# A change to a kernel

A Trainium2 kernel in Tile. Each change is traced through the code before it is run; then its result is given, and at the end why.

## The kernel

This version passes the check below. Parts that the changes do not touch are left out, as marked.

~~~python
import math
from contextlib import ExitStack
import concourse.bass as bass
import concourse.tile as tile
from concourse import mybir
from concourse.masks import make_causal_mask, make_identity
from concourse._compat import with_exitstack
F32 = mybir.dt.float32
BF16 = mybir.dt.bfloat16
I32 = mybir.dt.int32
U32 = mybir.dt.uint32
AF = mybir.ActivationFunctionType
ALU = mybir.AluOpType
AX = mybir.AxisListType
PSUM = bass.MemoryType.PSUM
P = 128
D = 256
# ... lines 18 to 22 left out
CAP = 640
@with_exitstack
def kernel_body(ctx: ExitStack, tc: tile.TileContext, a: dict, out: bass.AP):
    nc = tc.nc
    B = a["x"].shape[0]
    NT = B * P
    HALF = NT // 2
    const = ctx.enter_context(tc.tile_pool(name="const", bufs=1))
    xpool = ctx.enter_context(tc.tile_pool(name="xpool", bufs=1))
    wp = ctx.enter_context(tc.tile_pool(name="weights", bufs=1))
    small = ctx.enter_context(tc.tile_pool(name="small", bufs=4))
    def load(pool, shape, src, name, dtype=F32, eng=None):
        t = pool.tile(shape, dtype, name=name)
        (eng or nc.sync).dma_start(t, src)
        return t
    x_t = []
    x_t.append(load(xpool, [P, D], a["x"][0], "x_0"))
    layer0 = ctx.enter_context(ExitStack())
    mw = layer0.enter_context(tc.tile_pool(name="moe_w", bufs=2, side="right"))
    w0 = layer0.enter_context(tc.tile_pool(name="w0", bufs=1, side="right"))
    attn = ctx.enter_context(ExitStack())
    cpool = attn.enter_context(tc.tile_pool(name="ctxpool", bufs=1))
    prep = ctx.enter_context(ExitStack())
    pw0 = prep.enter_context(tc.tile_pool(name="prep", bufs=1))
    w0f = load(pw0, [P, 4, 2, D], a["w0"].rearrange("(c p) w o -> p w c o", p=P), "w0f")
    for b in range(1, B):
# ... lines 49 to 79 stand in the diff
    nc.vector.tensor_copy(identb, ident)
    ones = const.tile([P, P], F32, name="ones")
    nc.gpsimd.memset(ones, 1.0)
    nhalf = const.tile([P, 1], F32, name="nhalf")
    nc.gpsimd.memset(nhalf, -0.5)
    causal = const.tile([P, P], F32, name="causal")
    make_causal_mask(nc, causal, mask_val=NEG)
    caus = const.tile([P, P], BF16, name="caus")
    nc.vector.tensor_copy(caus, causal)
    causT = const.tile([P, P], BF16, name="causT")
    ones16 = const.tile([P, 2, 32], F32, name="ones16")
    ones8 = const.tile([P, 4, 32], F32, name="ones8")
    for t, per in ((ones16, 2), (ones8, 4)):
        nc.gpsimd.memset(t, 0.0)
        for i in range(per):
            nc.gpsimd.memset(t[:, i, i * 32 // per : (i + 1) * 32 // per], 1.0)
    pick = const.tile([P, 4, P], BF16, name="pick")
    nc.vector.tensor_copy(pick, hm[:, 6:10].unsqueeze(2).to_broadcast([P, 4, P]))
    above = const.tile([P, P], BF16, name="above")
    nc.gpsimd.memset(above, 1.0)
    nc.gpsimd.affine_select(
        above, above, pattern=[[1, P]], compare_op=ALU.is_gt, fill=0.0, base=0, channel_multiplier=-1
    )
    onesb = const.tile([P, P], BF16, name="onesb")
    nc.gpsimd.memset(onesb, 1.0)
    iota8 = const.tile([P, 8], F32, name="iota8")
    nc.gpsimd.iota(iota8, [[1, 8]], base=0, channel_multiplier=0, allow_small_or_imprecise_dtypes=True)
    gv = const.tile([P, B, 8], F32, name="gv")
    oh = const.tile([P, B, 2, 8], F32, name="oh")
    place = const.tile([P, B, 2], U32, name="place")
    free = [const.tile([P, 8], F32, name=f"free_{n}") for n in range(2)]
    nc.gpsimd.memset(free[0], 0.0)
    xs = tc.dram_tile([8 * CAP + 8 * NT, D], F32, name="xs")
# ... lines 113 to 121 left out
    def normalised(dst, src):
        st = small.tile([P, 6], F32, name="st")
# ... lines 124 to 128 left out
        nc.vector.tensor_scalar(dst, src, mv[:, 0:1], rstd, ALU.subtract, ALU.mult)
    evacuations = [0]
    def evacuate(dst, src):
        evacuations[0] += 1
        if evacuations[0] % 2:
            nc.vector.tensor_copy(dst, src)
        else:
            nc.scalar.copy(dst, src)
    def mm(*args, **kw):
        tc.keep_in_program_order(nc.tensor.matmul(*args, **kw))
    def turned(out, src, identity):
        tc.keep_in_program_order(nc.tensor.transpose(out, src, identity))
    def score_pools(st, pairs, singles, ahead=4):
        return dict(
            st=st.enter_context(tc.tile_pool(name="ps_st", bufs=pairs, space=PSUM)),
            o=st.enter_context(tc.tile_pool(name="ps_o", bufs=1, space=PSUM)),
            m=st.enter_context(tc.tile_pool(name="ps_m", bufs=singles, space=PSUM)),
            w=st.enter_context(tc.tile_pool(name="att_w", bufs=2)),
            q=st.enter_context(tc.tile_pool(name="att_q", bufs=ahead)),
            v=st.enter_context(tc.tile_pool(name="att_v", bufs=1)),
            p=st.enter_context(tc.tile_pool(name="att_p", bufs=5)),
        )
    def by_beats(H, lag, score, jobs):
        ends = [n for n, _ in jobs]
        for n in range(min(ends), (B - 1) * H + max(ends) + 1):
            s, t, v = (divmod(n - d, H) if 0 <= n - d < B * H else None for d in (0, lag, lag + 2))
            score["beat"](s, t)
            if v:
                score["sums"](*v)
            for at, job in jobs:
                b, rest = divmod(n - at, H)
                if rest == 0 and 0 <= b < B:
                    job(b)
    def head_columns(pool, keys, heads, name):
        hd = 32 * 4 * (2 if keys == 1 else 1) // heads
        per = 32 // hd
        tiles = []
        for n in range(4):
            t = pool.tile([P, heads // per * keys, per * (32 + hd)], F32, name=f"{name}_{n}")
            nc.gpsimd.memset(t, 0.0)
            tiles.append(t)
# ... lines 170 to 172 left out
    def max_columns(pool, name):
        tiles = []
        for n in range(2):
            t = pool.tile([P, 2, P], BF16, name=f"{name}_{n}")
            nc.gpsimd.memset(t, 0.0)
            tiles.append(t)
        return tiles
    def turned_maxima(pl, nm, parts, per):
        at = parts.rearrange("p c (g n) -> p c g n", g=4)
        rest = nm
        for t in range(3):
            part = at[:, :, :, 4 * t : 4 * t + per]
            nc.vector.tensor_copy(part, rest)
            if t < 2:
                left = pl["w"].tile([P, 2, 4, per], F32, name=f"left{t}")
                nc.vector.tensor_tensor(left, rest, part, ALU.subtract)
                rest = left
        pt = pl["m"].tile([P, 2, P], BF16, name="ps_m")
        for c in range(2):
            turned(pt[:, c, :], parts[:, c, :], identb)
        nmT = pl["w"].tile([P, 2, P], BF16, name="nmT")
        nc.scalar.copy(nmT, pt)
        return nmT
    def divided(pl, o):
        r = pl["w"].tile([P, D], F32, name="r")
        nc.scalar.activation(r, o[:, 1, :], AF.Ln)
        nc.scalar.activation(r, r, AF.Exp, scale=-1.0)
        oT = pl["w"].tile([P, 2, P], F32, name="oT")
        nc.vector.tensor_tensor(oT.rearrange("p c q -> p (c q)"), o[:, 0, :], r, ALU.mult)
        return oT
    def rows_of(g):
        return slice(32 * g, 32 * g + 32)
    def causal_scores(pl, kept, scale=1.0):
        def beat(s, t):
            if t:
                zt, gt = kept[t[0]], 2 * t[1]
                pt = pl["st"].tile([P, 2, 2, 2, P], F32, name="ps_st")
# ... lines 210 to 213 left out
                ps = pl["st"].tile([P, 2, 2, 2, P], F32, name="ps_st")
            for on, dst, mask in ((t, t and pt, causT), (s, s and ps, caus)):
                if on:
                    for g in range(2):
                        mm(
                            dst[:, g].rearrange("p c i t -> p (c i) t"), lhsT=identb,
                            rhs=mask.unsqueeze(1).to_broadcast([P, 4, P]), start=True, stop=False,
                        )
            if t:
                for i in range(2):
                    for g in range(2):
                        mm(
# ... lines 226 to 228 left out
            for c in range(2):
                if t:
                    for g in range(2):
                        mm(
# ... lines 233 to 235 left out
                if s:
                    for i in range(2):
                        for g in range(2):
                            mm(
# ... lines 240 to 242 left out
            if s:
                nc.vector.tensor_reduce(
                    zs["nm"].rearrange("p c g n -> p g c n")[:, gs : gs + 2], ps, AX.X, ALU.max, negate=True
                )
            if t:
                pT = pl["p"].tile([P, 2, 2, 2, P], F32, name="pT")
                nc.scalar.activation(pT, pt, AF.Exp, scale=scale)
                zt.setdefault("pT", []).append(pT)
        def sums(b, i):
            z = kept[b]
            if i == 0:
                z["o"] = pl["o"].tile([P, 2, D], F32, name="ps_o")
            o = z["o"]
            for c in range(2):
                for g in range(4):
                    mm(
# ... lines 259 to 261 left out
            for g in range(4):
                mm(
# ... lines 264 to 266 left out
        return dict(beat=beat, sums=sums)
    def cross_scores(pl, heads, kept):
# ... lines 269 to 274 left out
                pt = pl["st"].tile([P, 2, 2, D], F32, name="ps_st")
# ... lines 276 to 280 left out
                ps = pl["st"].tile([P, 2, 2, D], F32, name="ps_st")
# ... lines 282 to 308 left out
        def sums(b, u):
# ... lines 310 to 315 left out
            first, last = u == 0, u == heads // 2 - 1
# ... lines 317 to 330 left out
            t=st.enter_context(tc.tile_pool(name="ps_t", bufs=2, space=PSUM)),
            o=st.enter_context(tc.tile_pool(name="ps_o", bufs=1, space=PSUM)),
# ... lines 333 to 338 left out
        ps = pl["m"].tile([P, 2, P], F32, name="ps_m")
# ... lines 340 to 343 left out
        tiles = []
# ... lines 345 to 360 left out
    def cross_heads(pl, heads, q, k, v, masked=None):
# ... lines 362 to 366 left out
        first = True
        for j in range(per):
            for g in range(4):
                h = g * per + j
                rows = slice(32 * g, 32 * g + 32)
                ps = pl["s"].tile([P, 2, D], F32, name="ps_s")
                pr = pl["p"].tile([P, 2, D], F32, name="pr")
# ... lines 374 to 389 left out
                for qc in range(2):
                    nc.scalar.activation(
                        pr[:, qc, :], src[:, qc, :], AF.Exp, bias=nm[:, qc, h : h + 1], scale=sign,
                        accum_out=l[:, qc, h : h + 1],
# ... lines 394 to 399 left out
                for kc in range(2):
# ... lines 401 to 404 left out
                    first = False
# ... lines 406 to 442 left out
    ps = pprep.tile([P, 4], F32, name="ps_prep")
    nc.tensor.matmul(ps, lhsT=ones, rhs=asum, start=True, stop=True)
# ... lines 445 to 464 left out
    bias = w0.tile([P, 2, D], F32, name="bias")
# ... lines 466 to 471 left out
    some = const.tile([P, 2], F32, name="some")
# ... lines 473 to 487 left out
    with ExitStack() as st:
# ... lines 489 to 503 left out
        def turned_integers(qb, tag):
# ... lines 505 to 507 left out
            qT = pl["w"].tile([P, 2, P], BF16, name=f"qT_{tag}")
# ... lines 509 to 513 left out
        def step(b):
# ... lines 515 to 522 left out
            sv = small.tile([P, 1], F32, name="sv")
            nc.vector.tensor_mul(sv, isx, wmean[:, 2:3])
            kept[b] = xqT, row, sv
        def project(b):
            xqT, row, sv = kept[b]
# ... lines 528 to 562 left out
        def finish(b):
            oqT, so = kept.pop(b)
            po = pl["m"].tile([P, D], F32, name="ps_m")
            for c in range(2):
                mm(po, lhsT=oqT[:, c, :], rhs=wout[:, c, :], start=(c == 0), stop=(c == 1))
            xn = pl["w"].tile([P, D], F32, name="xn")
            nc.vector.scalar_tensor_tensor(xn, po, so, x_t[b], ALU.mult, ALU.add)
            normalised(x_t[b], xn)
# ... lines 571 to 583 left out
    def gate_turn(pl, b):
# ... lines 585 to 587 left out
        xT = pl["w"].tile([P, 2, P], F32, name="gate_xT")
        nc.scalar.copy(xT, pt)
        gates[b] = xT
    def gate(pl, b):
        xT = gates[b]
        pg = pl["m"].tile([P, 8], F32, name="ps_m")
# ... lines 594 to 598 left out
        nc.vector.tensor_reduce(gm, gw, AX.X, ALU.max, negate=True)
        gs = small.tile([P, 1], F32, name="gs")
        nc.scalar.activation(gw, gw, AF.Exp, bias=gm, accum_out=gs)
# ... lines 602 to 614 left out
    def places(pl, b):
# ... lines 616 to 619 left out
        at = small.tile([P, 8], F32, name="at")
# ... lines 621 to 624 left out
        pf = small.tile([P, 2], F32, name="place_f")
        nc.vector.tensor_reduce(pf, own_at, AX.X, ALU.add)
        past = small.tile([P, 2], F32, name="past")
        nc.vector.tensor_scalar(past, gf, float(NT - CAP), float(8 * CAP), ALU.mult, ALU.add)
        nc.vector.scalar_tensor_tensor(past, pf, float(CAP), past, ALU.is_ge, ALU.mult)
        nc.vector.scalar_tensor_tensor(pf, gf, float(CAP), pf, ALU.mult, ALU.add)
        nc.vector.tensor_tensor(place[:, b, :], pf, past, ALU.add)
        for n in range(2):
            nc.gpsimd.indirect_dma_start(
                out=xs[:, :], out_offset=bass.IndirectOffsetOnAxis(ap=place[:, b, n : n + 1], axis=0), in_=x_t[b],
                in_offset=None,
            )
    def cross_finish(pl, b, oT):
        po = pl["m"].tile([P, D], F32, name="ps_m")
        mm(po, lhsT=xw[:, 5, :], rhs=oT.rearrange("p c q -> p (c q)"), start=True, stop=True)
        xn = pl["w"].tile([P, D], F32, name="xn")
        nc.vector.scalar_tensor_tensor(xn, po, xb[:, 4:5], x_t[b], ALU.add, ALU.add)
        normalised(x_t[b], xn)
    def rope_cross_plain(st):
# ... lines 644 to 647 left out
        def side(b, n, src):
            pab = pl["m"].tile([P, 2, D], F32, name="ps_m")
            for i in range(2):
                mm(pab[:, i, :], lhsT=xw[:, 2 * n + i, :], rhs=src, start=True, stop=True)
            return rotated(pl, pab, n, "wq"[n])
        def queries(b):
            q = side(b, 0, x_t[b])
# ... lines 655 to 660 left out
        def values(b):
            pv = pl["m"].tile([P, 2, P], F32, name="ps_m")
            for kc in range(2):
                mm(pv[:, kc, :], lhsT=ctx_t[b][:, kc * P : (kc + 1) * P], rhs=xw[:, 4, :], start=True, stop=True)
            v = kept[b]["v"] = v8[b % 4]
            nc.vector.tensor_tensor(
                own_columns(v, 8), pv.rearrange("p c (g i d) -> p (c g) i d", g=4, i=4),
                bv2.rearrange("p (g i d) -> p g i d", g=8, i=4), ALU.add,
# ... lines 669 to 673 left out
        def finish(b):
            cross_finish(pl, b, kept.pop(b))
        by_beats(
            8, 10, cross_scores(pl, 16, kept),
            [(19, divide), (9, maxima), (-6, queries), (-5, keys), (4, values), (21, finish),
             (22, lambda b: gate_turn(pl, b)), (23, lambda b: gate(pl, b)), (24, lambda b: places(pl, b))],
        )
    def rope_cross_masked(st):
        pl = attention_pools(st)
        v8 = padded(pl["v"], 16, "v8")
        for b in range(B):
            rot = []
            for n, src in ((0, x_t[b]), (1, ctx_t[b])):
                pab = pl["m"].tile([P, 2, D], F32, name="ps_m")
                nc.tensor.matmul(pab[:, 0, :], lhsT=xw[:, 2 * n, :], rhs=src, start=True, stop=True)
                nc.tensor.matmul(pab[:, 1, :], lhsT=xw[:, 2 * n + 1, :], rhs=src, start=True, stop=True)
                rot.append(rotated(pl, pab, n, "w"))
# ... lines 691 to 694 left out
            for kc in range(2):
                nc.tensor.matmul(
                    pv[:, kc, :], lhsT=ctx_t[b][:, kc * P : (kc + 1) * P], rhs=xw[:, 4, :], start=True, stop=True
                )
            vn = pl["w"].tile([P, 2, P], F32, name="v")
            nc.vector.tensor_tensor(vn, pv, bv2.rearrange("p (c d) -> p c d", c=2), ALU.add)
# ... lines 701 to 706 left out
    taken_out = nc.values_load(n_out[0:1, 0:1], min_val=0, max_val=D * D)
    with tc.If(taken_out == 0) as cmp:
        with ExitStack() as st:
            rope_cross_plain(st)
    with cmp.Else():
        with ExitStack() as st:
            rope_cross_masked(st)
    def experts_by_place():
        with ExitStack() as st:
            hp = st.enter_context(tc.tile_pool(name="moe_h", bufs=2))
            ps_h = st.enter_context(tc.tile_pool(name="ps_h", bufs=2, space=PSUM))
            ps_x = st.enter_context(tc.tile_pool(name="ps_x", bufs=2, space=PSUM))
            ps_e = st.enter_context(tc.tile_pool(name="ps_e", bufs=2, space=PSUM))
            C = CAP // P
            H = CAP // 2
            for e in range(8):
                w1, w2, w3 = load_expert(e)
                xe = hp.tile([P, C, D], F32, name="xe")
                nc.sync.dma_start(xe, xs[e * CAP : (e + 1) * CAP, :].rearrange("(c p) d -> p c d", p=P))
                xT = hp.tile([P, 2, CAP], F32, name="xeT")
                for c0 in range(0, C, 2):
                    n = min(2, C - c0)
                    ps = ps_x.tile([P, 2, 2, P], F32, name="ps_x")
                    for c in range(n):
                        for h in range(2):
                            nc.tensor.transpose(ps[:, h, c, :], xe[:, c0 + c, h * P : (h + 1) * P], ident)
                    nc.vector.tensor_copy(
                        xT[:, :, c0 * P : (c0 + n) * P].rearrange("p h (c t) -> p h c t", c=n), ps[:, :, 0:n, :]
                    )
                h1 = hp.tile([P, 4, CAP], F32, name="h1")
                h2 = hp.tile([P, 4, CAP], F32, name="h2")
                for w, src, dst, parts, layer in ((w1, xT, h1, 2, 0), (w2, h1, h2, 4, 1)):
                    for hc in range(4):
                        ps = ps_h.tile([P, 2, 512], F32, name="ps_h")
# ... lines 741 to 746 left out
                        nc.scalar.activation(
                            dst[:, hc, :].rearrange("p (n t) -> p n t", n=2), ps[:, :, 0:H], AF.Gelu,
                            bias=b12[:, layer, e, hc : hc + 1],
                        )
                ye = hp.tile([P, C, D], F32, name="ye")
# ... lines 752 to 759 left out
    def experts_on_all():
        with ExitStack() as st:
            sp = st.enter_context(tc.tile_pool(name="moe_s", bufs=1))
            hp = st.enter_context(tc.tile_pool(name="moe_h", bufs=2))
            ps_h = st.enter_context(tc.tile_pool(name="ps_h", bufs=4, space=PSUM))
            ps_e = st.enter_context(tc.tile_pool(name="ps_e", bufs=3, space=PSUM))
            xT = sp.tile([P, 2, NT], F32, name="xT")
            for b in range(B):
                ps = ps_e.tile([P, 2, P], F32, name="ps_e")
                for c in range(2):
                    nc.tensor.transpose(ps[:, c, :], x_t[b][:, c * P : (c + 1) * P], ident)
                evacuate(xT[:, :, b * P : (b + 1) * P], ps)
            comb = sp.tile([P, B, 8], F32, name="comb")
            com1 = sp.tile([P, B, 8], F32, name="com1")
            for n, t in ((0, comb), (1, com1)):
                nc.vector.tensor_tensor(t, oh[:, :, n, :], gv[:, :, n : n + 1].to_broadcast([P, B, 8]), ALU.mult)
# ... lines 776 to 780 left out
            TB = min(512, NT)
            for e in range(8):
                w1, w2, w3 = load_expert(e)
                for tb in range(NT // TB):
                    cols = slice(tb * TB, (tb + 1) * TB)
                    h1 = hp.tile([P, 4, TB], F32, name="h1")
                    h2 = hp.tile([P, 4, TB], F32, name="h2")
                    for w, src, dst, parts, layer in ((w1, xT[:, :, cols], h1, 2, 0), (w2, h1, h2, 4, 1)):
                        for hc in range(4):
                            ps = ps_h.tile([P, TB], F32, name="ps_h")
# ... lines 791 to 795 left out
                            nc.scalar.activation(dst[:, hc, :], ps, AF.Gelu, bias=b12[:, layer, e, hc : hc + 1])
                    for s in range(TB // P):
                        b = tb * (TB // P) + s
# ... lines 799 to 803 left out
                        ye = hp.tile([P, D], F32, name="ye")
                        nc.vector.tensor_add(ye, ps, b3[:, e, :])
                        nc.vector.scalar_tensor_tensor(x_t[b], ye, comb[:, b, e : e + 1], x_t[b], ALU.mult, ALU.add)
    most1 = const.tile([P, 1], F32, name="most1")
    nc.vector.tensor_reduce(most1, free[B % 2], AX.X, ALU.max)
    most_i = const.tile([P, 1], I32, name="most_i")
    nc.vector.tensor_copy(most_i, most1)
    fullest = nc.values_load(most_i[0:1, 0:1], min_val=0, max_val=NT)
    with tc.If(fullest <= CAP) as cmp:
        experts_by_place()
    with cmp.Else():
        experts_on_all()
    layer0.close()
    fw = ctx.enter_context(tc.tile_pool(name="ffn_w", bufs=1, side="right"))
    fdn = load(fw, [P, 2, 512], a["f_downT"].rearrange("(c p) e -> p c e", p=P), "fdn")
    fup = load(fw, [P, 4, D], a["f_up"].rearrange("(c p) h -> p c h", p=P), "fup")
    fgw = load(fw, [P, 2, 1024], a["f_gate_w"].rearrange("(c p) i -> p c i", p=P), "fgw")
    fuw = load(fw, [P, 2, 1024], a["f_up_w"].rearrange("(c p) i -> p c i", p=P), "fuw")
    fdw = load(fw, [P, 8, D], a["f_down_w"].rearrange("(c p) h -> p c h", p=P), "fdw")
    with ExitStack() as st:
        pl = score_pools(st, 2, 3, 6)
        v16 = head_columns(pl["v"], 1, 16, "v16")
        nmx = max_columns(pl["v"], "nmx")
# ... lines 827 to 833 stand in the diff
            ye = []
            for n in range(2):
                y = pl["q"].tile([P, D], F32, name=f"y{n}")
                nc.gpsimd.indirect_dma_start(
                    out=y, out_offset=None, in_=ys[:, :],
                    in_offset=bass.IndirectOffsetOnAxis(ap=place[:, b, n : n + 1], axis=0),
                )
                ye.append(y)
            kept[b] = ye
        def combine(b):
            for n, y in enumerate(kept[b]):
                nc.vector.scalar_tensor_tensor(x_t[b], y, gv[:, b, n : n + 1], x_t[b], ALU.mult, ALU.add)
            normalised(x_t[b], x_t[b])
        def latent_turn(b):
            pt = pl["m"].tile([P, 2, P], F32, name="ps_m")
            for c in range(2):
                turned(pt[:, c, :], x_t[b][:, c * P : (c + 1) * P], ident)
            xTb = pl["w"].tile([P, 2, P], F32, name="xTb")
            nc.vector.tensor_copy(xTb, pt)
            qz = pl["q"].tile([P, 2, 2, P], F32, name="qz")
            for i in range(2):
                nc.scalar.activation(qz[:, :, i, :], pt, AF.Copy, scale=hm[:, i : i + 1])
            if b == 0:
                tc.keep_in_program_order(nc.scalar.preload_act_table_set("natural_log_exp_and_others"))
            kept[b] = qz, xTb
        def latent(b):
            qz, xTb = kept[b]
            pc = pl["m"].tile([P, 64], F32, name="ps_m")
            for c in range(2):
                mm(pc, lhsT=xTb[:, c, :], rhs=w1d[:, c, :], start=(c == 0), stop=(c == 1))
# ... lines 864 to 868 left out
        def latent_keys(b):
            qz, ckv = kept[b]
            pt = pl["m"].tile([64, P], F32, name="ps_m")
            turned(pt, ckv, ident)
            ckvT = pl["w"].tile([64, P], F32, name="ckvT")
            nc.scalar.copy(ckvT, pt)
            kept[b] = qz, ckvT
        def operands(b):
            qz, ckvT = kept[b]
            pkv = pl["m"].tile([P, 2, D], F32, name="ps_m")
            for oc in range(2):
                cols = slice(oc * P, (oc + 1) * P)
                mm(pkv[:, 0, cols], lhsT=absT[:, cols], rhs=ckvT, start=True, stop=True)
            mm(pkv[:, 1, :], lhsT=ckvT, rhs=w1uv, start=True, stop=True)
# ... lines 883 to 885 left out
            nc.scalar.copy(own_columns(v, 16), pkv[:, 1, :].rearrange("p (g i d) -> p g i d", g=8, i=2))
# ... lines 887 to 891 left out
        def finish(b):
            oT = kept.pop(b)
            po = pl["m"].tile([P, D], F32, name="ps_m")
            for c in range(2):
                mm(po, lhsT=oT[:, c, :], rhs=w1o[:, c, :], start=(c == 0), stop=(c == 1))
            xn = pl["w"].tile([P, D], F32, name="xn")
            nc.vector.tensor_add(xn, x_t[b], po)
            normalised(x_t[b], xn)
        by_beats(
            2, 3, causal_scores(pl, kept),
            [(6, divide), (2, maxima), (7, finish), (-2, operands), (-3, latent_keys), (-4, latent), (-5, latent_turn),
             (-6, combine), (-8, fetch)],
        )
    with ExitStack() as st:
# ... lines 906 to 908 left out
        kept = {}
        def queries(b):
            z = pl["q"].tile([P, 2, D], F32, name="z")
            for i in range(2):
                nc.gpsimd.tensor_scalar_mul(z[:, i, :], x_t[b], hm[:, i : i + 1])
            kept[b] = dict(qz=z, k=ctx_t[b])
        def values(b):
            pv = pl["m"].tile([P, 2, P], F32, name="ps_m")
            for c in range(2):
                turned(pv[:, c, :], ctx_t[b][:, c * P : (c + 1) * P], ident)
            v = kept[b]["v"] = v16[b % 4]
            nc.scalar.copy(own_columns(v, 16), pv.rearrange("p c (g i d) -> p (c g) i d", g=4, i=2))
        def maxima(b):
            kept[b]["nmT"] = turned_maxima(pl, kept[b]["nm"], nmx[b % 2], 2)
        def finish(b):
            oT = divided(pl, kept.pop(b)["o"])
            xn = pl["w"].tile([P, D], F32, name="xn")
            nc.vector.tensor_add(xn, x_t[b], oT.rearrange("p c q -> p (c q)"))
            normalised(x_t[b], xn)
        by_beats(4, 6, cross_scores(pl, 8, kept), [(11, finish), (5, maxima), (0, values), (-2, queries)])
# ... lines 929 to 1065 stand in the diff
    row = np.arange(P)
    c = row % 8
    mate = row + np.where(c < 2, 2, np.where(c < 4, -2, 0))
    theta = np.float32(1.0) / np.float32(10000.0) ** (np.arange(0, 4, 2, dtype=np.float32) / np.float32(4))
    angle = np.arange(D, dtype=np.float32)[None, :] * theta[c % 2][:, None]
    turn = (c < 4)[:, None]
    sign = np.where(c < 2, -1.0, 1.0).astype(np.float32)[:, None]
    rope = np.stack([np.where(turn, np.cos(angle), 1.0), np.where(turn, sign * np.sin(angle), 0.0)], 1)
    masks = [((row % 32) // 16 == j) * 0.25 for j in range(2)]
    masks += [((row % 32) // 8 == j) / math.sqrt(8.0) for j in range(4)]
    masks += [((row % 32 < 12) & (row % 4 == j)) * 1.0 for j in range(4)]
    wq, wk, wv, wo = (i[f"L0_xattn_w{n}"] for n in "qkvo")
    bq, bk, bo = (i[f"L0_xattn_b{n}"] for n in "qko")
    mask = i["mask_1x1x2048x2048_if1"][0, 0]
    return {
        "x": i["x"],
        "ctx": i["ctx_2048"],
        "mask": mask,
        "maskT": mask.T,
        "head_masks": np.stack(masks, 1).astype(np.float32),
        "head_columns": np.stack([np.tile(m * 4.0, 2) for m in masks[:2]]).astype(np.float32),
        "rope": rope.astype(np.float32),
        "w0": np.stack([i[f"L0_attn_w_{n}"].T for n in "qkvo"], 1),
        "xw": np.stack([wq.T, wq[mate].T, wk.T, wk[mate].T, wv.T, wo.T], 1),
        "xb": np.stack([bq, bq[mate], bk, bk[mate], bo], 1),
        "bv2": np.concatenate([i["L0_xattn_bv"]] * 2),
        "wg": i["L0_ffn_Wg"],
        "bg": i["L0_ffn_bg"],
# ... lines 1094 to 1096 left out
        "b12": np.stack([i[f"L0_ffn_b{n}"].reshape(8, 4, P).transpose(2, 0, 1) for n in (1, 2)], 1),
        "b3": i["L0_ffn_b3"],
        "l1_wqT": i["L1_attn_W_q"].T,
        "l1_wuk": i["L1_attn_W_uk"],
        "l1_wdT": i["L1_attn_Wd_kv"].T,
        "l1_wuvT": i["L1_attn_W_uv"].T,
        "l1_woT": i["L1_attn_W_o"].T,
# ... lines 1104 to 1106 left out
        "f_keys": i["L1_ffn_keys"],
        "f_downT": i["L1_ffn_down_embed"].T,
# ... lines 1109 to 1113 left out
def kernel(**inputs):
# ... lines 1115 to 1119 left out
    for name, v in layouts(inputs).items():
        v = np.ascontiguousarray(v)
        arrays[f"in_{name}_dram"] = v
        args[name] = nc.dram_tensor(
# ... lines 1124 to 1131 left out
~~~

## The check

Each version is built for the chip and then run in the instruction-level simulator with its race detector on. The run must end, and the outputs must be finite and agree with the reference within bounds. A version can fail by a data race, a semaphore race, a deadlock, NaN or inf, wrong values, a read of memory that it has not written, or a refusal by the build. The simulator fills memory that was never written with NaN and refuses most reads of bytes that still belong to an earlier tile. Tile gives a tile its slot at its first write; tiles of one tag take their slots in the order in which the code first writes them, while other ready work may be reordered; a deadlock over slots is found when the kernel is built. The race detector takes semaphore waits and drains, with what follows from them, as order. Queue order serves between TensorE's matmuls and transposes, except in the row-tile case below; on another engine it does not order a compute instruction's write after an earlier compute instruction's read, whatever the distance. It also counts as data races, when nothing orders them, two engines on one PSUM bank and 32-partition quadrant, reads included; two matmuls from different row tiles of one tiling mode into one bank and quadrant; and two Pool instructions in which different Q7 cores both read or both write the same 16 partitions, the cores being counted from each operand's start partition. A wait on an engine's compute instruction covers its earlier compute instructions. Most reads of SBUF or PSUM bytes last written under another tensor's name are refused, padding included.

## Change 1, to the kernel above

~~~diff
--- before.py
+++ after.py
@@ -49,31 +49,33 @@
         x_t.append(load(xpool, [P, D], a["x"][b], f"x_{b}"))
     hm = load(const, [P, 10], a["head_masks"], "hm")
     hcols = load(pw0, [P, 2, D], a["head_columns"].partition_broadcast(P), "hcols")
-    xw = load(wp, [P, 6, P], a["xw"], "xw", eng=nc.gpsimd)
-    xb = load(wp, [P, 5], a["xb"], "xb", eng=nc.gpsimd)
-    bv2 = load(wp, [P, D], a["bv2"].partition_broadcast(P), "bv2", eng=nc.gpsimd)
-    rope = load(wp, [P, 2, D], a["rope"], "rope", eng=nc.gpsimd)
+    xw = load(cpool, [P, 6, P], a["xw"], "xw", eng=nc.gpsimd)
+    xb = load(cpool, [P, 5], a["xb"], "xb", eng=nc.gpsimd)
+    bv2 = load(cpool, [P, D], a["bv2"].partition_broadcast(P), "bv2", eng=nc.gpsimd)
+    rope = load(cpool, [P, 2, D], a["rope"], "rope", eng=nc.gpsimd)
     mk_i = load(pw0, [P, 2, D], a["mask"].rearrange("(c p) k -> p c k", p=P), "mk_i", I32, nc.gpsimd)
     mkT_i = load(pw0, [P, 2, D], a["maskT"].rearrange("(c p) q -> p c q", p=P), "mkT_i", I32, nc.gpsimd)
     ctx_t = [load(cpool, [P, D], a["ctx"][b], f"ctx_{b}", eng=nc.gpsimd) for b in range(B)]
-    wg = load(wp, [P, 2, 8], a["wg"].rearrange("(c p) n -> p c n", p=P), "wg", eng=nc.gpsimd)
-    bg = load(wp, [P, 8], a["bg"].partition_broadcast(P), "bg", eng=nc.gpsimd)
-    b12 = load(wp, [P, 2, 8, 4], a["b12"], "b12", eng=nc.gpsimd)
+    wg = load(cpool, [P, 2, 8], a["wg"].rearrange("(c p) n -> p c n", p=P), "wg", eng=nc.gpsimd)
+    bg = load(cpool, [P, 8], a["bg"].partition_broadcast(P), "bg", eng=nc.gpsimd)
+    b12 = load(cpool, [P, 2, 8, 4], a["b12"], "b12", eng=nc.gpsimd)
     b3 = load(w0, [P, 8, D], a["b3"].rearrange("e d -> (e d)").partition_broadcast(P).rearrange("p (e d) -> p e d", e=8), "b3", eng=nc.gpsimd)
     def load_expert(e):
         w1 = load(mw, [P, 2, 512], a["W1"][e].rearrange("(c p) h -> p c h", p=P), "w1", eng=nc.sync)
         w2 = load(mw, [P, 4, 512], a["W2"][e].rearrange("(c p) h -> p c h", p=P), "w2", eng=nc.sync)
         w3 = load(mw, [P, 4, D], a["W3"][e].rearrange("(c p) h -> p c h", p=P), "w3", eng=nc.sync)
         return w1, w2, w3
-    w1q = load(wp, [P, 2, D], a["l1_wqT"].rearrange("(c p) o -> p c o", p=P), "w1q", eng=nc.gpsimd)
-    w1uk = load(wp, [P, 2, 64], a["l1_wuk"].rearrange("(c p) l -> p c l", p=P), "w1uk", eng=nc.gpsimd)
-    w1d = load(wp, [P, 2, 64], a["l1_wdT"].rearrange("(c p) l -> p c l", p=P), "w1d", eng=nc.gpsimd)
-    w1uv = load(wp, [64, D], a["l1_wuvT"], "w1uv", eng=nc.gpsimd)
-    w1o = load(wp, [P, 2, D], a["l1_woT"].rearrange("(c p) o -> p c o", p=P), "w1o", eng=nc.gpsimd)
+    w1q = load(cpool, [P, 2, D], a["l1_wqT"].rearrange("(c p) o -> p c o", p=P), "w1q", eng=nc.gpsimd)
+    w1uk = load(cpool, [P, 2, 64], a["l1_wuk"].rearrange("(c p) l -> p c l", p=P), "w1uk", eng=nc.gpsimd)
+    w1d = load(cpool, [P, 2, 64], a["l1_wdT"].rearrange("(c p) l -> p c l", p=P), "w1d", eng=nc.gpsimd)
+    w1uv = load(cpool, [64, D], a["l1_wuvT"], "w1uv", eng=nc.gpsimd)
+    w1o = load(cpool, [P, 2, D], a["l1_woT"].rearrange("(c p) o -> p c o", p=P), "w1o", eng=nc.gpsimd)
     gamma = load(wp, [P, 64], a["gamma"].partition_broadcast(P), "gamma", eng=nc.gpsimd)
     beta = load(wp, [P, 64], a["beta"].partition_broadcast(P), "beta", eng=nc.gpsimd)
     fq = load(wp, [P, 2, P], a["f_wq"].rearrange("(c p) o -> p c o", p=P), "fq", eng=nc.gpsimd)
-    fkeys = load(wp, [64, 2, 64], a["f_keys"].rearrange("t d k -> d t k"), "fkeys", eng=nc.gpsimd)
+    fkeys = wp.tile([P, 2, 64], F32, name="fkeys")
+    for hf in range(2):
+        nc.gpsimd.dma_start(fkeys[hf * 64 : (hf + 1) * 64], a["f_keys"].rearrange("t d k -> d t k"))
     ident = const.tile([P, P], F32, name="ident")
     make_identity(nc, ident)
     identb = const.tile([P, P], BF16, name="identb")
@@ -827,7 +829,7 @@
         ps = pl["m"].tile([64, D], F32, name="ps_m")
         for c in range(2):
             nc.tensor.matmul(ps, lhsT=w1uk[:, c, :], rhs=w1q[:, c, :], start=(c == 0), stop=(c == 1))
-        absT = const.tile([64, D], F32, name="absT")
+        absT = cpool.tile([64, D], F32, name="absT")
         nc.vector.tensor_copy(absT, ps)
         kept = {}
         def fetch(b):
@@ -929,137 +931,246 @@
     attn.close()
     with ExitStack() as st:
         sp = st.enter_context(tc.tile_pool(name="ffn_s", bufs=1))
-        hp = st.enter_context(tc.tile_pool(name="ffn_h", bufs=2))
+        gp = st.enter_context(tc.tile_pool(name="ffn_g", bufs=3))
         ap = st.enter_context(tc.tile_pool(name="ffn_a", bufs=3))
         ps_h = st.enter_context(tc.tile_pool(name="ps_f", bufs=4, space=PSUM))
         ps_t = st.enter_context(tc.tile_pool(name="ps_x", bufs=2, space=PSUM))
         ps_o = st.enter_context(tc.tile_pool(name="ps_y", bufs=2, space=PSUM))
+        first = st.enter_context(ExitStack())
+        hp = first.enter_context(tc.tile_pool(name="ffn_h", bufs=2))
+        NR = B // 2
+        TB = min(512, NT)
         xT = sp.tile([P, 2, NT], F32, name="fxT")
-        for b in range(B):
+        eT = sp.tile([P, 4, NT], F32, name="eT")
+        rt = sp.tile([P, NR, 2, 2, 64], F32, name="rt")
+        counts = sp.tile([P, NR, 2, 3], F32, name="counts")
+        def turn_block(b):
             ps = ps_t.tile([P, 2, P], F32, name="ps_x")
             for c in range(2):
-                nc.tensor.transpose(ps[:, c, :], x_t[b][:, c * P : (c + 1) * P], ident)
+                turned(ps[:, c, :], x_t[b][:, c * P : (c + 1) * P], ident)
             evacuate(xT[:, :, b * P : (b + 1) * P], ps)
-        qT = sp.tile([64, 2, HALF, 2], F32, name="fqT")
-        QB = min(512, HALF)
-        for t in range(2):
-            for r0 in range(0, HALF, QB):
-                for hf in range(2):
-                    ps = ps_h.tile([64, QB], F32, name="ps_f")
-                    for c in range(2):
-                        nc.tensor.matmul(
-                            ps, lhsT=fq[:, c, hf * 64 : (hf + 1) * 64], rhs=xT[:, c, t * HALF + r0 : t * HALF + r0 + QB],
-                            start=(c == 0), stop=(c == 1),
-                        )
-                    evacuate(qT[:, t, r0 : r0 + QB, hf], ps)
-        sv = sp.tile([P, B, 2, 8], F32, name="sv")
-        si = sp.tile([P, B, 2, 8], U32, name="si")
-        for T in range(B):
-            ps = ps_t.tile([P, 2, 64], F32, name="ps_x")
+        def route(R):
+            pq = ps_o.tile([P, 2, P], F32, name="ps_y")
             for t in range(2):
-                nc.tensor.matmul(
-                    ps[:, t, :], lhsT=qT[:, t, 64 * T : 64 * T + 64, :].rearrange("d r h -> d (r h)"),
-                    rhs=fkeys[:, t, :], start=True, stop=True,
+                tok = slice((t * NR + R) * P, (t * NR + R + 1) * P)
+                for c in range(2):
+                    mm(pq[:, t, :], lhsT=fq[:, c, :], rhs=xT[:, c, tok], start=(c == 0), stop=(c == 1))
+            q = hp.tile([P, 2, P], F32, name="fq_T")
+            nc.scalar.copy(q, pq)
+            return q
+        def score(R, q):
+            for hf in range(2):
+                ps = ps_t.tile([P, 2, 64], F32, name="ps_x")
+                rows = slice(hf * 64, hf * 64 + 64)
+                for t in range(2):
+                    mm(ps[:, t, :], lhsT=q[rows, t, :], rhs=fkeys[rows, t, :], start=True, stop=True)
+                nc.scalar.copy(rt[:, R, hf], ps)
+        def best(R):
+            sv = hp.tile([P, 2, 2, 8], F32, name="sv")
+            for hf in range(2):
+                for t in range(2):
+                    nc.vector.max(sv[:, hf, t, :], rt[:, R, hf, t, :])
+            al = hp.tile([P, 2, 8, 8], F32, name="al")
+            nc.vector.tensor_tensor(
+                al, sv[:, :, 0, :].unsqueeze(3).to_broadcast([P, 2, 8, 8]),
+                sv[:, :, 1, :].unsqueeze(2).to_broadcast([P, 2, 8, 8]), ALU.add,
+            )
+            sc = hp.tile([P, 2, 8], F32, name="sc")
+            for hf in range(2):
+                nc.vector.max(sc[:, hf, :], al[:, hf].rearrange("p i j -> p (i j)"))
+            return sv, al, sc
+        def weights(R, sv, al, sc):
+            all512 = [P, 2, 8, 64]
+            S = hp.tile(all512, F32, name="S", bufs=1)
+            nc.vector.tensor_tensor(
+                S, rt[:, R, :, 0, 0:8].unsqueeze(3).to_broadcast(all512),
+                rt[:, R, :, 1, :].unsqueeze(2).to_broadcast(all512), ALU.add,
+            )
+            top = hp.tile([P, 2], F32, name="top")
+            nc.vector.tensor_scalar_mul(top, sc[:, :, 0], -1.0)
+            w8 = hp.tile([P, 2, 8], F32, name="w8")
+            wl = hp.tile([P, 2, 64], F32, name="wl")
+            ex = hp.tile([P, 2, 512], F32, name="ex")
+            z = hp.tile([P, 2], F32, name="z")
+            for hf in range(2):
+                one = top[:, hf : hf + 1]
+                nc.scalar.activation(w8[:, hf, :], sc[:, hf, :], AF.Exp, bias=one, accum_out=z[:, hf : hf + 1])
+                nc.scalar.activation(wl[:, hf, :], al[:, hf].rearrange("p i j -> p (i j)"), AF.Exp, bias=one)
+                nc.scalar.activation(ex[:, hf, :], S[:, hf].rearrange("p a b -> p (a b)"), AF.Exp, bias=one)
+            rz = hp.tile([P, 2], F32, name="rz")
+            nc.vector.reciprocal(rz, z)
+            si = hp.tile([P, 2, 8], U32, name="si")
+            for hf in range(2):
+                nc.vector.max_index(si[:, hf, :], sv[:, hf, 0, :], rt[:, R, hf, 0, :])
+            own = hp.tile([P, 2, 8], F32, name="own")
+            nc.vector.tensor_copy(own, si)
+            nc.vector.tensor_scalar(own, own, 7.5, None, ALU.is_lt)
+            m = hp.tile([P, 2, 8, 8], F32, name="m64")
+            nc.vector.tensor_tensor(
+                m, al, sc[:, :, 7:8].unsqueeze(3).to_broadcast([P, 2, 8, 8]), ALU.is_ge
+            )
+            mo = hp.tile([P, 2, 8, 8], F32, name="mo")
+            nc.vector.tensor_tensor(mo, m, own.unsqueeze(3).to_broadcast([P, 2, 8, 8]), ALU.mult)
+            nc.vector.tensor_reduce(counts[:, R, :, 0], m.rearrange("p h i j -> p h (i j)"), AX.X, ALU.add)
+            nc.vector.tensor_reduce(counts[:, R, :, 1], mo.rearrange("p h i j -> p h (i j)"), AX.X, ALU.add)
+            nc.vector.tensor_tensor(m, m, mo, ALU.subtract)
+            nc.vector.tensor_tensor(m.rearrange("p h i j -> p h (i j)"), m.rearrange("p h i j -> p h (i j)"), wl, ALU.mult)
+            rest = hp.tile([P, 2], F32, name="rest")
+            nc.vector.tensor_reduce(rest, m.rearrange("p h i j -> p h (i j)"), AX.X, ALU.add)
+            E = hp.tile([P, 2, 512], F32, name="E")
+            for hf in range(2):
+                M = hp.tile([P, 512], F32, name="M", bufs=1)
+                nc.vector.tensor_scalar(
+                    M, S[:, hf].rearrange("p a b -> p (a b)"), sc[:, hf, 7:8], None, ALU.is_ge
                 )
-            rt = hp.tile([P, 2, 64], F32, name="rt")
-            nc.scalar.copy(rt, ps)
-            for t in range(2):
-                nc.vector.max(sv[:, T, t, :], rt[:, t, :])
-                nc.vector.max_index(si[:, T, t, :], sv[:, T, t, :], rt[:, t, :])
-        al = sp.tile([P, B, 8, 8], F32, name="al")
-        nc.vector.tensor_tensor(
-            al, sv[:, :, 0, :].unsqueeze(3).to_broadcast([P, B, 8, 8]),
-            sv[:, :, 1, :].unsqueeze(2).to_broadcast([P, B, 8, 8]), ALU.add,
-        )
-        sf = sp.tile([P, B, 2, 8], F32, name="sf")
-        nc.vector.tensor_copy(sf, si)
-        nc.vector.tensor_scalar_mul(sf[:, :, 0, :], sf[:, :, 0, :], 64.0)
-        ai = sp.tile([P, B, 8, 8], F32, name="ai")
-        nc.vector.tensor_tensor(
-            ai, sf[:, :, 0, :].unsqueeze(3).to_broadcast([P, B, 8, 8]),
-            sf[:, :, 1, :].unsqueeze(2).to_broadcast([P, B, 8, 8]), ALU.add,
-        )
-        nc.vector.tensor_scalar_min(ai, ai, 511.0)
-        sc = sp.tile([P, B, 8], F32, name="sc")
-        pk = sp.tile([P, B, 8], U32, name="pk")
-        for T in range(B):
-            af = al[:, T].rearrange("p i j -> p (i j)")
-            nc.vector.max(sc[:, T, :], af)
-            nc.vector.max_index(pk[:, T, :], sc[:, T, :], af)
-        pf = sp.tile([P, B, 8], F32, name="pf")
-        nc.vector.tensor_copy(pf, pk)
-        pw = sp.tile([P, B, 8], F32, name="pw")
-        nc.vector.tensor_tensor(pw, sc, sc[:, :, 0:1].to_broadcast([P, B, 8]), ALU.subtract)
-        nc.scalar.activation(pw, pw, AF.Exp)
-        pr = sp.tile([P, B], F32, name="pr")
-        nc.vector.tensor_reduce(pr, pw, AX.X, ALU.add)
-        nc.vector.reciprocal(pr, pr)
-        nc.vector.tensor_tensor(pw, pw, pr.unsqueeze(2).to_broadcast([P, B, 8]), ALU.mult)
-        iota = sp.tile([P, 512], F32, name="iota")
-        nc.gpsimd.iota(iota, [[1, 512]], base=0, channel_multiplier=0, allow_small_or_imprecise_dtypes=True)
-        io64 = iota[:, 0:64].unsqueeze(1).to_broadcast([P, 8, 64])
-        eT = sp.tile([P, 4, NT], F32, name="eT")
-        for T in range(B):
-            eq = hp.tile([P, 8, 64], F32, name="eq")
-            nc.vector.tensor_tensor(eq, pf[:, T, :].unsqueeze(2).to_broadcast([P, 8, 64]), io64, ALU.is_equal)
-            nc.vector.tensor_tensor(
-                eq, eq, ai[:, T].rearrange("p i j -> p (i j)").unsqueeze(1).to_broadcast([P, 8, 64]), ALU.mult
-            )
-            ix = hp.tile([P, 8], F32, name="ix")
-            nc.vector.tensor_reduce(ix, eq, AX.X, ALU.add)
-            sums = []
-            for n, eng in ((0, nc.vector), (4, nc.gpsimd)):
-                acc = hp.tile([P, 512], F32, name=f"acc{n}")
-                for m in range(4):
-                    oh = acc if m == 0 else ap.tile([P, 512], F32, name="oh")
-                    nc.vector.tensor_scalar(
-                        oh, iota, ix[:, n + m : n + m + 1], pw[:, T, n + m : n + m + 1], ALU.is_equal, ALU.mult
-                    )
-                    if m:
-                        eng.tensor_tensor(acc, acc, oh, ALU.add)
-                sums.append(acc)
-            nc.vector.tensor_add(sums[0], sums[0], sums[1])
+                none = hp.tile([P, 512], BF16, name="none", bufs=1)
+                nc.scalar.activation(none, M, AF.Copy, accum_out=counts[:, R, hf, 2:3])
+                nc.vector.scalar_tensor_tensor(E[:, hf, :], M, rz[:, hf : hf + 1], ex[:, hf, :], ALU.mult, ALU.mult)
+                nc.vector.scalar_tensor_tensor(
+                    E[:, hf, 511:512], rest[:, hf : hf + 1], rz[:, hf : hf + 1], E[:, hf, 511:512], ALU.mult, ALU.add
+                )
+            return E
+        def turn_weights(R, hf, E):
             ps = ps_t.tile([P, 4, P], F32, name="ps_x")
             for ec in range(4):
-                nc.tensor.transpose(ps[:, ec, :], sums[0][:, ec * P : (ec + 1) * P], ident)
-            nc.scalar.copy(eT[:, :, T * P : (T + 1) * P], ps)
-        TB = min(512, NT)
-        for tb in range(NT // TB):
+                turned(ps[:, ec, :], E[:, ec * P : (ec + 1) * P], ident)
+            nc.scalar.copy(eT[:, :, bass.ds(2 * R * P + hf, P, step=2)], ps)
+        def gate_up(tb, ic):
             cols = slice(tb * TB, (tb + 1) * TB)
-            gT = hp.tile([P, 8, TB], F32, name="gT", bufs=1)
-            for ic in range(8):
-                pg = ps_h.tile([P, TB], F32, name="ps_f")
-                pu = ps_h.tile([P, TB], F32, name="ps_f")
-                for w, pd in ((fgw, pg), (fuw, pu)):
-                    for c in range(2):
-                        nc.tensor.matmul(
-                            pd, lhsT=w[:, c, ic * P : (ic + 1) * P], rhs=xT[:, c, cols], start=(c == 0), stop=(c == 1)
-                        )
-                g = ap.tile([P, TB], F32, name="g")
-                nc.scalar.activation(g, pg, AF.Silu)
-                nc.vector.tensor_mul(gT[:, ic, :], g, pu)
-            aT = hp.tile([P, 4, TB], F32, name="aT", bufs=1)
+            pg = ps_h.tile([P, TB], F32, name="ps_f")
+            pu = ps_h.tile([P, TB], F32, name="ps_f")
+            for w, pd in ((fgw, pg), (fuw, pu)):
+                for c in range(2):
+                    mm(pd, lhsT=w[:, c, ic * P : (ic + 1) * P], rhs=xT[:, c, cols], start=(c == 0), stop=(c == 1))
+            g = ap.tile([P, TB], F32, name="g")
+            tc.keep_in_program_order(nc.scalar.activation(g, pg, AF.Silu))
+            if ic == 0:
+                gTs[tb] = gp.tile([P, 8, TB], F32, name="gT")
+            nc.vector.tensor_mul(gTs[tb][:, ic, :], g, pu)
+        gTs = {}
+        items = [(tb, ic) for tb in range(NT // TB) for ic in range(8)]
+        def some_gate_up(n):
+            for _ in range(min(n, len(items))):
+                gate_up(*items.pop(0))
+        state = {}
+        for R in range(NR):
+            for b in (R, NR + R):
+                turn_block(b)
+            if R:
+                score(R - 1, state.pop(("q", R - 1)))
+            state["q", R] = route(R)
+            if R:
+                state["b", R - 1] = best(R - 1)
+        score(NR - 1, state.pop(("q", NR - 1)))
+        state["b", NR - 1] = best(NR - 1)
+        E = {}
+        for R in range(NR + 1):
+            if R < NR:
+                E[R] = weights(R, *state.pop(("b", R)))
+            some_gate_up(3 if R < NR else 0)
+            if R:
+                for hf in range(2):
+                    turn_weights(R - 1, hf, E[R - 1][:, hf, :])
+        odd = sp.tile([P, NR, 2], F32, name="odd")
+        nc.vector.tensor_tensor(odd, counts[:, :, :, 0], counts[:, :, :, 2], ALU.add)
+        nc.vector.tensor_tensor(odd, odd, counts[:, :, :, 1], ALU.subtract)
+        odds = sp.tile([P, 1], F32, name="odds")
+        nc.vector.tensor_reduce(odds, odd.rearrange("p r h -> p (r h)"), AX.X, ALU.add)
+        nc.vector.tensor_scalar_add(odds, odds, -8.0 * 2 * NR)
+        ps = ps_o.tile([P, 1], F32, name="ps_y")
+        mm(ps, lhsT=ones, rhs=odds, start=True, stop=True)
+        n_equal = sp.tile([P, 1], I32, name="n_equal")
+        nc.vector.tensor_copy(n_equal, ps)
+        equal = nc.values_load(n_equal[0:1, 0:1], min_val=0, max_val=P * NR * 2 * 1024)
+        def chosen_one_by_one(st):
+            ep = st.enter_context(tc.tile_pool(name="equal", bufs=1))
+            iota = ep.tile([P, 512], F32, name="iota")
+            nc.gpsimd.iota(iota, [[1, 512]], base=0, channel_multiplier=0, allow_small_or_imprecise_dtypes=True)
+            io64 = iota[:, 0:64].unsqueeze(1).to_broadcast([P, 8, 64])
+            for R in range(NR):
+                for hf in range(2):
+                    sv = ep.tile([P, 2, 8], F32, name="sv1")
+                    si = ep.tile([P, 2, 8], U32, name="si1")
+                    for t in range(2):
+                        nc.vector.max(sv[:, t, :], rt[:, R, hf, t, :])
+                        nc.vector.max_index(si[:, t, :], sv[:, t, :], rt[:, R, hf, t, :])
+                    al = ep.tile([P, 8, 8], F32, name="al1")
+                    nc.vector.tensor_tensor(
+                        al, sv[:, 0, :].unsqueeze(2).to_broadcast([P, 8, 8]),
+                        sv[:, 1, :].unsqueeze(1).to_broadcast([P, 8, 8]), ALU.add,
+                    )
+                    sf = ep.tile([P, 2, 8], F32, name="sf1")
+                    nc.vector.tensor_copy(sf, si)
+                    nc.vector.tensor_scalar_mul(sf[:, 0, :], sf[:, 0, :], 64.0)
+                    ai = ep.tile([P, 8, 8], F32, name="ai1")
+                    nc.vector.tensor_tensor(
+                        ai, sf[:, 0, :].unsqueeze(2).to_broadcast([P, 8, 8]),
+                        sf[:, 1, :].unsqueeze(1).to_broadcast([P, 8, 8]), ALU.add,
+                    )
+                    nc.vector.tensor_scalar_min(ai, ai, 511.0)
+                    sc = ep.tile([P, 8], F32, name="sc1")
+                    pk = ep.tile([P, 8], U32, name="pk1")
+                    af = al.rearrange("p i j -> p (i j)")
+                    nc.vector.max(sc, af)
+                    nc.vector.max_index(pk, sc, af)
+                    pf = ep.tile([P, 8], F32, name="pf1")
+                    nc.vector.tensor_copy(pf, pk)
+                    pw = ep.tile([P, 8], F32, name="pw1")
+                    nc.vector.tensor_tensor(pw, sc, sc[:, 0:1].to_broadcast([P, 8]), ALU.subtract)
+                    nc.scalar.activation(pw, pw, AF.Exp)
+                    pr = ep.tile([P, 1], F32, name="pr1")
+                    nc.vector.tensor_reduce(pr, pw, AX.X, ALU.add)
+                    nc.vector.reciprocal(pr, pr)
+                    nc.vector.tensor_tensor(pw, pw, pr.to_broadcast([P, 8]), ALU.mult)
+                    eq = ep.tile([P, 8, 64], F32, name="eq1")
+                    nc.vector.tensor_tensor(eq, pf.unsqueeze(2).to_broadcast([P, 8, 64]), io64, ALU.is_equal)
+                    nc.vector.tensor_tensor(
+                        eq, eq, ai.rearrange("p i j -> p (i j)").unsqueeze(1).to_broadcast([P, 8, 64]), ALU.mult
+                    )
+                    ix = ep.tile([P, 8], F32, name="ix1")
+                    nc.vector.tensor_reduce(ix, eq, AX.X, ALU.add)
+                    acc = ep.tile([P, 512], F32, name="acc1")
+                    for k in range(8):
+                        oh1 = acc if k == 0 else eq.rearrange("p k j -> p (k j)")
+                        nc.vector.tensor_scalar(oh1, iota, ix[:, k : k + 1], pw[:, k : k + 1], ALU.is_equal, ALU.mult)
+                        if k:
+                            nc.vector.tensor_tensor(acc, acc, oh1, ALU.add)
+                    turn_weights(R, hf, acc)
+        with tc.If(equal > 0) as cmp:
+            with ExitStack() as st2:
+                chosen_one_by_one(st2)
+        first.close()
+        hp = st.enter_context(tc.tile_pool(name="ffn_b", bufs=2))
+        def down(tb):
+            cols = slice(tb * TB, (tb + 1) * TB)
+            aT = hp.tile([P, 4, TB], F32, name="aT")
             for ec in range(4):
                 ps = ps_h.tile([P, TB], F32, name="ps_f")
                 for c in range(2):
-                    nc.tensor.matmul(
-                        ps, lhsT=fdn[:, c, ec * P : (ec + 1) * P], rhs=xT[:, c, cols], start=(c == 0), stop=(c == 1)
-                    )
+                    mm(ps, lhsT=fdn[:, c, ec * P : (ec + 1) * P], rhs=xT[:, c, cols], start=(c == 0), stop=(c == 1))
                 g = ap.tile([P, TB], F32, name="g")
                 nc.scalar.activation(g, ps, AF.Silu)
                 nc.vector.tensor_mul(aT[:, ec, :], g, eT[:, ec, cols])
+            return aT
+        def finish(tb, aT):
             for s in range(TB // P):
                 b = tb * (TB // P) + s
                 tok = slice(s * P, (s + 1) * P)
                 po = ps_o.tile([P, D], F32, name="ps_y")
                 for ic in range(8):
-                    nc.tensor.matmul(po, lhsT=gT[:, ic, tok], rhs=fdw[:, ic, :], start=(ic == 0), stop=False)
+                    mm(po, lhsT=gTs[tb][:, ic, tok], rhs=fdw[:, ic, :], start=(ic == 0), stop=False)
                 for ec in range(4):
-                    nc.tensor.matmul(po, lhsT=aT[:, ec, tok], rhs=fup[:, ec, :], start=False, stop=(ec == 3))
+                    mm(po, lhsT=aT[:, ec, tok], rhs=fup[:, ec, :], start=False, stop=(ec == 3))
                 xn = hp.tile([P, D], F32, name="fxn")
                 nc.vector.tensor_add(xn, x_t[b], po)
                 normalised(x_t[b], xn)
                 nc.sync.dma_start(out[b], x_t[b])
+        aTs = [down(0)]
+        for tb in range(NT // TB):
+            if tb + 1 < NT // TB:
+                some_gate_up(8 if tb + 2 >= NT // TB else 0)
+                aTs.append(down(tb + 1))
+            finish(tb, aTs[tb])
 def layouts(inputs):
     import numpy as np
     i = {k: np.asarray(v) for k, v in inputs.items()}
~~~

### Trace

1. Hunks in order.
- Hunk 1: `xw`, `xb`, `bv2`, `rope`, `wg`, `bg`, `b12`, `w1q`, `w1uk`, `w1d`, `w1uv`, `w1o` move from `wp` to `cpool`. `fkeys` becomes `[P, 2, 64]`, loaded twice, once per 64 partitions.
- Hunk 2: `absT` moves from `const` to `cpool`.
- Hunk 3: the FFN is rewritten. New pools are `ffn_g` (bufs=3), `equal` inside a `tc.If`, and `ffn_b`; `ffn_h` is now opened under `first`. PSUM pools stay at 4+2+2 slots. `gate_up` calls come from a list `items`, and `gTs` holds `gT` tiles.

2. Hunks 1 and 2. `cpool` is freed at `attn.close()`, which stands before the FFN. The printed readers of the moved tiles (`side`, `values`, `rope_cross_masked`, `cross_finish`, the experts, the matmuls whose result is copied into `absT`, `latent`, `operands`, `finish`) all come before that line. The FFN reads `fq`, `fkeys`, `ident` and `ones`, which stay in `wp` and `const`. The two `fkeys` DMAs write partitions 0-63 and 64-127, so all of it is written before `score`.

3. The value of B is not printed. `CAP = 640` with 8 experts and two choices per token fits NT = 2048 (mean 512 per expert), so B = 16 is taken. That gives NR = 8, TB = 512, 4 blocks and 32 `items`.

4. PSUM. `ps_f` is `[P, 512]` fp32, 2 KiB, 4 banks. `ps_x` is at most `[P, 4, P]`, 2 KiB, 2 banks. `ps_y` is at most 1 KiB, 2 banks. The total is 8. In `score`, hf = 0 uses rows 0-63 and hf = 1 rows 64-127, which are different row tiles. Each hf takes its own `ps_t.tile(...)` inside the loop, so the two live tiles lie in two banks. `lhsT` and `rhs` both use `rows`, so their start partitions match.

5. Slots in `ffn_h`. `best` is called for R = 0..7 (seven calls in the loop, one after it) before any `weights` call. Each call allocates `sv`, `al` and `sc` from `hp`, bufs=2. The question is whether `best(2)` can get a slot.
- `sv` of R = 0 is last read by `max_index(si[:, hf, :], sv[:, hf, 0, :], ...)` in `weights(0)`. `al` is last read in `m` and `wl`, and `sc` in `M`.
- `weights(0)` reads `rt[:, 0]`, `sv`, `al` and `sc` of R = 0. It writes the tags `S`, `top`, `w8`, `wl`, `ex`, `z`, `rz`, `si`, `own`, `m64`, `mo`, `rest`, `E`, `M`, `none`, each for the first time. None of its Vector or Scalar instructions is pinned behind `best(2)`.
- Ready work may be reordered, so `weights(0)` can run ahead of `best(2)` and release the slots.

6. The chain goes on, and `E` decides it. `best(2)` needs `weights(0)`, `best(3)` needs `weights(1)`, and `best(4)` needs `weights(2)`.
- In `weights(2)`, the last `sc` reader is the `M` write for hf = 1. `M` has bufs=1, so it needs `M` of hf = 0 released.
- That release follows the write of `E[:, 0, :]`, which needs an `E` slot. With bufs=2, E[2] waits for E[0], which is read by the transposes of `turn_weights(0, hf)`.
- Those are `turned(...)` calls, kept in program order on TensorE after all `turn_block`, `route` and `score` matmuls, and after six `gate_up` calls.
- The `score` and `route` matmuls need `ps_x` and `ps_y` slots, freed by copies into `rt`, `xT` and `q`, and `q` needs an `fq_T` slot, freed by the `score` matmuls; none of these depends on `best`. So TensorE gets through them.
- The `gate_up` Silu is also under `keep_in_program_order`. It needs a `g` slot (3 of them), released by `tensor_mul`, which needs only `gT` of block 0.
- No cycle exists here. The chain unrolls as `turn_weights(R)`, then E[R+2], then `best(R+4)`.

7. Counting `items`. `some_gate_up(3)` runs for R = 0..7, taking 24 items, which covers tb = 0, 1, 2. That uses three `gT` tiles, filling `ffn_g` exactly. The last loop runs as follows:
- tb = 0: `tb + 2 >= 4` is false, so 0 items, then `down(1)` and `finish(0)`.
- tb = 1: 0 items, then `down(2)` and `finish(1)`. aT[2] needs the slot of aT[0], freed by `finish(0)`, which comes earlier.
- tb = 2: 8 items for block 3. Its `gT` takes the slot freed by `finish(0)`. Then `down(3)` and `finish(2)`.
- tb = 3: `finish(3)` reads a complete `gTs[3]`.

8. Layout. The old `qT[:, t, r, hf]` gave score row g = 2r + hf over r in 0..1023, with half t taken from token t·HALF + r. The new `route(R)` takes block t·NR + R, so r = 128R + p. `turn_weights` writes columns `ds(2*R*P + hf, P, step=2)`, which is 2r + hf. R = 7, hf = 1 ends at 1793 + 254 = 2047. All columns of `eT` are written before `down`.

9. Values. The old index is `min(64·i0 + i1, 511)`. Entries with i0 < 8 map directly, and `S` covers those 512 sums with the same fp32 add as `al`. Chosen entries with i0 ≥ 8 go to 511 through `rest`.
- An entry of `S` at or above `sc[7]` with a factor outside the top 8 means a tie. The count `c0 + c2 - c1 - 8` is then positive, since c0 ≥ 8 and c2 > c1, and the fallback rewrites `eT`.
- The `exp` arguments are at most 0, and `z` ≥ about 1.
- All three `counts` columns are written for every R and hf.

10. SBUF per partition while `first` is open, in bytes.
- `xpool` 16384; `ffn_w` 4096+4096+8192+8192+8192 = 32768.
- `ffn_s`: `fxT` 16384, `eT` 32768, `rt` 8192, small tiles about 400.
- `ffn_g` 3×16384 = 49152; `ffn_a` 3×2048 = 6144. The sum so far is about 162,200.
- `ffn_h`: `fq_T` 2048, `S` 4096, `ex` 8192, `E` 8192, `M` 2048, `none` 1024, `al`/`wl`/`m64`/`mo` 4096, small tiles about 900, for about 30,600.
- `equal`: 2048×3 + 512 + about 500 = about 7,150.
- Printed `const`: about 6,300. `wp`: `gamma`, `beta`, `fq`, `fkeys` 2048.
- The total is about 208,300. The Trainium skill, SBUF — State Buffer, gives about 208 KiB usable.
- About 4,500 bytes remain for `small` (4 slots per tag) and the `const` tiles in lines left out, which cannot be counted.
- After `first.close()`, `ffn_b` needs 2×8192 + 2×1024 = 18,432, less than `ffn_h` gave back.

11. Operands. `odds` is `[P, 1]` fp32 as the moving operand, into one PSUM column. Every Vector operation with two SBUF inputs starts at partition 0, and `tensor_mul(..., g, pu)` has one PSUM input. `none` is a bf16 output that is never read, while its accumulator output goes to fp32 `counts`. The `tc.If` has no `Else`, which is optional. The `gT` tiles stay live across it, and `turn_weights` inside it needs only `ps_x`, which is free by then.

12. Weighing. No printed line gives a certain fault. The riskiest place is the eight `best` results in two-slot tags. That is closed because `weights(R)` carries no ordering behind later `best` calls and its `E` slot is freed by `turn_weights(R - 1, ...)`, which depends on no later `best`. The second risk is the tight SBUF total, under the limit on the printed tiles. The forecast is a pass, with a slot deadlock or a space refusal as the alternatives.

Verdict before the run: it passes the check (chance of passing: 57 in 100).

### Result

The version passed the check.

## Why change 1 passed

A near version deadlocked:

~~~text
DeadlockException: Deadlock detected!
Tile gT_23440 (needed by I-23441, InstTensorTensor from kernel.py::1049) is waiting for a slot of tag 'gT' (without tag= or offset=, a tile's tag is its name) of pool 'ffn_g' (bufs=3); all of that tag's slots are held by gT_22822, gT_22997, gT_23241.
Tile ps_f_24378 (needed by I-24379, InstMatmult from kernel.py::140) is waiting for a slot of tag 'ps_f' (without tag= or offset=, a tile's tag is its name) of pool 'ps_f' (bufs=4); all of that tag's slots are held by ps_f_23433, ps_f_23443, ps_f_23452, ps_f_24372.
[cut]
~~~

From that version to this one:

~~~diff
--- before.py
+++ after.py
@@ -960,10 +960,10 @@
             return q
         def score(R, q):
-            ps = ps_t.tile([P, 2, 2, 64], F32, name="ps_x")
             for hf in range(2):
+                ps = ps_t.tile([P, 2, 64], F32, name="ps_x")
                 rows = slice(hf * 64, hf * 64 + 64)
                 for t in range(2):
-                    mm(ps[:, hf, t, :], lhsT=q[rows, t, :], rhs=fkeys[rows, t, :], start=True, stop=True)
-            nc.scalar.copy(rt[:, R], ps)
+                    mm(ps[:, t, :], lhsT=q[rows, t, :], rhs=fkeys[rows, t, :], start=True, stop=True)
+                nc.scalar.copy(rt[:, R, hf], ps)
         def best(R):
             sv = hp.tile([P, 2, 2, 8], F32, name="sv")
@@ -1068,5 +1068,5 @@
             if R < NR:
                 E[R] = weights(R, *state.pop(("b", R)))
-            some_gate_up(3)
+            some_gate_up(3 if R < NR else 0)
             if R:
                 for hf in range(2):
~~~

The tightest place is the tag `gT` in `ffn_g`, which has `bufs=3`. A `gT` slot comes free only after `finish(tb, ...)` has read `gTs[tb]`, and `finish(0)` is written after the weights loop. So that loop can give slots to three blocks at most. The rule comes from the code: `some_gate_up(3 if R < NR else 0)`.

B is not printed. With B = 16 the loop makes nine trips, and the guard lets eight of them take items: 24 items, blocks 0, 1 and 2, three slots.

The near version called `some_gate_up(3)` on all nine trips. That is 27 items, so (3,0), (3,1) and (3,2) came before `finish(0)`. The message shows a fourth `gT` waiting while three hold the slots. Its `tensor_mul` cannot run, so its `pu` stays held; likely the three blocked `pu` tiles are among the four `ps_f` holders named. A matmul, likely in `down`, then waits for a `ps_f` slot. `mm` keeps TensorE in program order, so the matmuls of `finish(0)`, which would free a `gT` slot, stand behind it. The fourth `ps_f` holder, likely also in `down`, needs its Silu, which waits for a `g` slot, and the three blocked `tensor_mul` hold all three `g` slots; so the cycle is closed. The other difference, a `ps_x` tile for each `hf` in `score`, touches neither `gT` nor `ps_f`.

In the passing version block 3 is issued at tb = 2, after `finish(0)` and `finish(1)`. A deadlock found while building gives no program; the pass itself is a simulator result, and a chip was not run.

The trace in hindsight. Step 7 decided it: 24 items fill the three `gT` slots, and block 3 follows `finish(0)`.

The chain of step 6 holds: `turn_weights(0)` follows six `gate_up` calls, whose `tensor_mul` needs no later `best` than `best(1)`. Step 12 is false in saying that the `E` slot of `weights(R)` is freed by `turn_weights(R - 1, ...)`. With `bufs=2` it is freed by `turn_weights(R - 2, ...)`, as step 6 has it with E[2] waiting for E[0]. The conclusion stands, since that call depends on no later `best` either.

Step 3 guessed B = 16; the three `gT` holders in the message fit it. Step 10 rested on left-out tiles. The result settles both open doubts: the two-slot `best` tags do not deadlock, and SBUF suffices.

When a change hoists producers from a work list ahead of a consumer that program order holds behind work they can block, count the list items taken on every trip, the extra last trip included, and check that the tiles opened before the first release do not exceed the tag's `bufs`.
